# A change to a kernel

A Trainium2 kernel in raw Bass. Each change is traced through the code before it is run; then its result is given, and at the end why.

## The inputs

From the reference program:

~~~python
kernel_name = 'mk_early_fusion_embed_d1_tok_img1024_r4_e29e15'
~~~

The reference program's inputs, by name, type and shape:

~~~text
x: float32 [32, 3, 96, 96]
x_txt: int32 [32, 77]
L0_tok_W: float32 [256, 768]
L0_tok_b: float32 [256]
L0_tok_cls_token: float32 [1, 1, 256]
L0_tok_pos_enc: float32 [1, 37, 256]
L0_txt_tok_emb: float32 [50257, 256]
L0_txt_pos_emb: float32 [5000, 256]
L0_txt_W_in: float32 [4, 1024, 256]
L0_txt_conv_w: float32 [4, 512, 1, 4]
L0_txt_conv_b: float32 [4, 512]
L0_txt_W_B: float32 [4, 64, 512]
L0_txt_W_C: float32 [4, 512, 64]
L0_txt_D_vec: float32 [4, 512]
L0_txt_W_out: float32 [4, 256, 512]
L0_txt_ln_g: float32 [4, 256]
L0_txt_ln_b: float32 [4, 256]
L0_attn_wqk: float32 [256, 128]
L0_attn_bqk: float32 [128]
L0_attn_gamma: float32 [2, 128]
L0_attn_beta: float32 [2, 128]
L0_attn_wv: float32 [256, 256]
L0_attn_bv: float32 [256]
L0_attn_rel_bias: float32 [32]
L0_ffn_w_router: float32 [8, 256]
L0_ffn_w_gate: float32 [8, 512, 256]
L0_ffn_w_up: float32 [8, 512, 256]
L0_ffn_w_down: float32 [8, 256, 512]
L0_ffn_ln_gamma: float32 [256]
L0_ffn_ln_beta: float32 [256]
~~~

## The kernel

This version passes the check below. Parts that the changes do not touch are left out, as marked.

~~~python
from contextlib import ExitStack
import concourse.bass as bass
from concourse import mybir
F32 = mybir.dt.float32
F32R = mybir.dt.float32r
I32 = mybir.dt.int32
U32 = mybir.dt.uint32
ACT = mybir.ActivationFunctionType
ALU = mybir.AluOpType
AX = mybir.AxisListType.X
P = 128
BATCH, TXT, PATCHES = 32, 77, 36
SEQ = 1 + PATCHES + TXT
D = 256
DC = D // P
IN_CH = 768
INNER, STATE, LAYERS = 512, 64, 4
FC = INNER // P
GB = 4
GROUPS = BATCH // GB
STEPS = LAYERS * GROUPS
KEEP = STEPS - GROUPS
GT = GB * TXT
TILE_ROWS = (104, 104, 100)
TILE_AT = (0, 104, 208)
TR = TILE_ROWS[0]
NT = len(TILE_ROWS)
# ... lines 28 to 33 left out
GS = GB * SEQ
EXPERTS, FFN = 8, 512
# ... lines 36 to 44 left out
BIAS_CUT = SEQ // 3
COUNT_STEPS = -(-TOKENS // P)
EPS = 1e-5
DECAY, INP = 0.95, 0.05
# ... lines 49 to 73 left out
        self.eng, self.sem, self.base, self.n, self.per = eng, sem, iteration * per, 0, per
# ... lines 75 to 79 left out
    def wait(self, n):
        self.eng.wait_ge(self.sem, self.base + n)
    def done(self):
        assert self.n == self.per, self.n
def wait(eng, sem, value):
    if not (isinstance(value, int) and value <= 0):
        eng.wait_ge(sem, value)
def settled(eng, sem):
    eng.sem_inc(sem, 1)
# ... lines 89 to 92 left out
def live(step):
    return step is not None
# ... lines 95 to 104 left out
def build(nc, patches, patches_tail, tokens, tok_w, tok_b, cls, pos_enc, tok_emb, pos_emb, w_in, w_b, w_c, w_out,
          small, ln_gb, wqk, wv, bv, rel_bias, w_gate, w_up, w_down, ffn_gb, consts, out):
    ctx = ExitStack()
    with ctx:
        def sb(name, shape, dt=F32):
            return ctx.enter_context(nc.sbuf_tensor(name, shape, dt))
        def sem(name):
            return ctx.enter_context(nc.semaphore(name))
        seq = nc.dram_tensor("seq", (TOKENS, D), F32, kind="Internal").ap()
# ... lines 114 to 140 left out
        def part(arena, cols, shape=None, rows=P):
            v = arena[0:rows, at[0]:at[0] + cols]
            at[0] += cols
            assert at[0] <= arena.shape[1], (at[0], arena.shape)
            return v
        at = [0]
        arena_b = sb("arena_b", [P, 9856])
        at[0] = 0
        u, sg = [], []
        for k in range(2):
            u.append(part(arena_b, FC * GT).rearrange("p (c t) -> p c t", c=FC))
            sg.append(part(arena_b, FC * GT).rearrange("p (c t) -> p c t", c=FC))
        y_full = part(arena_b, FC * GT).rearrange("p (c t) -> p c t", c=FC)
        decay = part(arena_b, GT)
        n = part(arena_b, NT * D, rows=TR).rearrange("p (j d) -> p j d", j=NT)
        stats = part(arena_b, NT * 6, rows=TR).rearrange("p (j s) -> p j s", j=NT)
        mv = part(arena_b, NT * 2, rows=TR).rearrange("p (j s) -> p j s", j=NT)
# ... lines 158 to 183 stand in the diff
            w_hi, w_lo = [], []
            for k in range(2):
# ... lines 186 to 192 stand in the diff
        padbuf = sb("padbuf", [P, EXPERTS + SPARE, ROW])
        at[0] = 0
# ... lines 195 to 199 left out
        H2 = 2 * W_COLS
        h_flat = h_all[:, :, :].rearrange("p b d -> p (b d)")
        at[0] = 0
# ... lines 203 to 209 left out
        at[0] = 0
# ... lines 211 to 228 left out
        before = part(arena_b, GB * 8, rows=SEQ).rearrange("p (k e) -> p k e", k=GB)
# ... lines 230 to 234 left out
        at[0] = 0
# ... lines 236 to 245 left out
        at[0] = 0
# ... lines 247 to 252 left out
        at[0] = 0
# ... lines 254 to 259 left out
        bank = [ctx.enter_context(nc.psum_tensor(f"bank{k}", [P, 512], F32)) for k in range(8)]
        ld_cst = sem("ld_cst")
        ld_text = sem("ld_text")
        ld_text_rest = sem("ld_text_rest")
        ld_layer, split_hi, split_lo = sem("ld_layer"), sem("split_hi"), sem("split_lo")
        split_c_hi, split_c = sem("split_c_hi"), sem("split_c")
# ... lines 266 to 269 left out
        ld_late = sem("ld_late")
        ld_toks = sem("ld_toks")
        ld_pat = [sem(f"ld_pat{k}") for k in range(2)]
        ld_ffn = sem("ld_ffn")
        ld_h = sem("ld_h")
        seq_stored = [sem(f"seq_stored{k}") for k in range(3)]
        posb_ready = sem("posb_ready")
        cls_ready = sem("cls_ready")
        pat_mm = sem("pat_mm")
        pat_ready = sem("pat_ready")
        zeroed = sem("zeroed")
        bias_seq = sem("bias_seq")
        emb_ready = [sem(f"emb_ready{k}") for k in range(2)]
        ident_ready = sem("ident_ready")
        pe_x, act_acc, dve_conv, dve_tap = sem("pe_x"), sem("act_acc"), sem("dve_conv"), sem("dve_tap")
# ... lines 285 to 290 stand in the diff
        pool_ng, rows_kept = sem("pool_ng"), sem("rows_kept")
        dve_passed, pool_passed, sp_passed, act_passed = (
            sem("dve_passed"), sem("pool_passed"), sem("sp_passed"), sem("act_passed"))
# ... lines 294 to 316 left out
        seq_b = seq.rearrange("(b s) d -> b s d", s=SEQ)
        def conv_w(layer, c, tap):
            return SML(W_CONV + (layer * FC + c) * 4 + tap)
        def group_rows(tile, g):
            return tile[:, bass.ds(g * (NT * D), NT * D)].rearrange("p (j d) -> p j d", j=NT)
        ZEROED = 6
        pieces = []
        for j in range(NT):
            t = TILE_AT[j]
            while t < TILE_AT[j] + TILE_ROWS[j]:
                b, p = divmod(t, TXT)
                m = min(TXT - p, TILE_AT[j] + TILE_ROWS[j] - t)
# ... lines 329 to 335 stand in the diff
                             (wc_raw[0:STATE, :], w_c[:, layer]), (wc_raw[STATE:P, :], w_c[:, layer])):
                eng.dma_start(dst, src).then_inc(ld_layer, 16)
        SPLITS = GROUPS - 2
        SPLIT_COLS = W_COLS // SPLITS
        assert SPLIT_COLS * SPLITS == W_COLS
        def split_part(g):
            return bass.ds(g * SPLIT_COLS - 2 * SPLIT_COLS, SPLIT_COLS)
        def in_half(half, layer, d, cut):
            return half[layer % 2][:, d * 2 * INNER + cut.start:d * 2 * INNER + cut.stop]
        def out_half(half, layer, c):
            return half[layer % 2][:, WIN_COLS + c * D:WIN_COLS + (c + 1) * D]
        B_GATE, B_STATE = 2, 5
        x_bank = lambda c: bank[c % 2]
        wc_bank = lambda c: bank[3 + c % 2]
# ... lines 350 to 354 left out
        def _(sp):
# ... lines 356 to 360 left out
            def store_patches(i, k, seqs=PT_SEQS):
                sp.wait_ge(pat_ready, i + 1)
                for q in range(seqs):
                    sp.dma_start(seq_b[bass.ds(i * PT_SEQS + q, 1), 1:1 + PATCHES, :].rearrange("b s d -> (b s) d"),
                                 pat_out[k][q * PATCHES:(q + 1) * PATCHES, :]).then_inc(seq_stored[k], 16)
            with sp.Fori(0, PT_FULL // 2 - 1) as pair:
                for k in range(2):
                    i = pair * 2 + k
                    sp.wait_ge(pat_mm, i + 1)
                    sp.dma_start(pat[k][:, :, :], patches[bass.ds(i + 2, 1)].rearrange("a p c t -> (a p) c t"))\
# ... lines 371 to 374 left out
            store_patches(PT_FULL - 2, 0)
            store_patches(PT_FULL - 1, 1)
# ... lines 377 to 384 stand in the diff
                sp.wait_ge(split_lo, layer * SPLITS)
                sp.wait_ge(split_c, layer)
# ... lines 387 to 397 stand in the diff
                wait(sp, ld_h, g * 16)
# ... lines 399 to 410 stand in the diff
                load_fused(g)
            sp.dma_start(ffn_s, ffn_gb.partition_broadcast(SEQ)).then_inc(ld_late, 16)
            for dst, src in ((wg_s, w_gate), (wu_s, w_up), (wd_s, w_down)):
                sp.dma_start(dst, src).then_inc(ld_ffn, 16)
# ... lines 415 to 418 left out
            for e in range(EXPERTS):
                row = sp.value_load(padrow_i[0:1, e:e + 1], min_val=e * REGION, max_val=e * REGION + TOKENS)
                sp.dma_start(xrows[bass.ds(row, P), :], padbuf[:, e, :]).then_inc(pad_sent, 16)
# ... lines 422 to 426 left out
            def load_block(j, k):
                row = sp.value_load(row_i[0:1, bass.ds(j, 1)], min_val=0, max_val=XROWS - P)
                sp.dma_start(x_g[k], xrows[bass.ds(row, P), :]).then_inc(x_in[k], 16)
# ... lines 430 to 439 left out
            def final_step(g, k):
                if has(g):
                    wait(sp, y_summed, g - 1)
                    settled(sp, sp_passed)
                    sp.dma_start(y12[k], yrows[bass.ds(g * (2 * GS), 2 * GS)]
# ... lines 445 to 448 left out
        def _(act):
            act.dma_start(tokens_s[:, :], tokens).then_inc(ld_toks, 16)
            act.dma_start(tokb, tok_b.partition_broadcast(PT)).then_inc(ld_pos, 16)
            for q in range(PT_SEQS):
                act.dma_start(posb[q * PATCHES:(q + 1) * PATCHES, :], pos_enc[1:1 + PATCHES, :]).then_inc(ld_pos, 16)
            act.dma_start(cls_s, cls.partition_broadcast(BATCH)).then_inc(ld_pos, 16)
            act.dma_start(pos0, pos_enc[0].partition_broadcast(BATCH)).then_inc(ld_pos, 16)
# ... lines 456 to 463 stand in the diff
            act.dma_start(tab_s[:, :], rel_bias.partition_broadcast(SEQ)).then_inc(ld_attn, 16)
            act.dma_start(bv_s, bv.partition_broadcast(SEQ)).then_inc(ld_attn, 16)
            act.wait_ge(ld_cst, 32)
            for k in range(3):
                act.activation(ident_r[:, k * P:(k + 1) * P], ident, ACT.Copy, scale=(0.0, 1.0, 0.0)[k])\
                    .then_inc(ident_ready, 1)
            def xt_copy(t, g, layer, d):
                act.wait_ge(pe_t, t * 2 + (d + 1))
                wait(act, xt_split, t * 2 + (d - 1))
                hi = xt_hi[:, d, bass.ds(g * GT, GT)]
                if layer < 0:
                    act.activation(x_full[d], bank[7 - d][:, 0:GT], ACT.Copy)
                    act.activation(hi, bank[7 - d][:, 0:GT], ACT.Copy).then_inc(act_xt, 1)
                else:
# ... lines 478 to 488 stand in the diff
                act.activation(w_hi[layer % 2][:, part], w_raw[:, part], ACT.Copy).then_inc(split_hi, parts)
            for d in range(DC):
                xt_copy(0, 0, -1, d)
            with act.Fori(1, GROUPS // 2) as g:
                for d in range(DC):
# ... lines 494 to 499 stand in the diff
            def conv_start(s, c):
                act.wait_ge(pe_x, s * FC + c + 1)
                wait(act, dve_c, (s - 2) * FC + c + 1)
                act.activation(u[s % 2][:, c, :], x_bank(c)[:, 0:GT], ACT.Identity,
# ... lines 504 to 509 stand in the diff
                wait(act, dve_y, (s - 2) * FC + c + 1)
                act.activation(sg[s % 2][:, c, :], bank[B_GATE][:, 0:GT], ACT.Silu).then_inc(act_g, 1)
            def upper_half(s, c):
                act.wait_ge(dve_y, s * FC + c + 1)
                wait(act, pe_o, s)
                act.activation(y_hi[:, c, :], y_full[:, c, :], ACT.Copy).then_inc(act_y, 1)
            def upper_state(s):
# ... lines 517 to 526 stand in the diff
                    conv_silu(b, 3)
                if live(a):
                    gate_silu(a, 0)
# ... lines 530 to 563 left out
            def gate_values(g, half):
                act.wait_ge(a_vm, g * 2 + (half + 1))
                wait(act, a_om, g * 2 - 1 + half)
                act.activation(a_v[:, 2 * half:2 * half + 2, :],
                               bank[3][0:SEQ, :].rearrange("p (k d) -> p k d", k=2), ACT.Silu).then_inc(a_vs, 1)
            def attn_step(g, k):
                if has(g):
                    for d in range(DC):
                        act.wait_ge(a_tr, g * 2 + (d + 1))
                        wait(act, a_vm, g * 2)
                        act.activation(a_nt[:, d, :], bank[d][:, 0:GS], ACT.Copy).then_inc(a_trc, 1)
                if has(g - 2):
                    for d in range(DC):
                        act.wait_ge(m_tr, (g - 2) * 2 + (d + 1))
                        wait(act, m_lm, g - 2)
                        act.activation(m_t[:, d, :], bank[(6, 0)[d]][:, 0:GS], ACT.Copy).then_inc(m_trc, 1)
# ... lines 580 to 583 left out
                if has(g):
                    act.wait_ge(a_qkm, g + 1)
                    wait(act, a_qkd, g)
                    act.activation(a_qk, bank[2][:, 0:GS], ACT.Silu, bias=SML(W_QK)).then_inc(a_qks, 1)
# ... lines 588 to 592 left out
                if has(g - 2):
                    act.wait_ge(m_norm, g - 1)
                    act.activation(a_x[k][1][:, :, 0:D], a_x[k][0][:, :, 0:D], ACT.Copy).then_inc(m_row2, 1)
                if has(g):
                    gate_values(g, 0)
                if has(g - 2):
                    act.wait_ge(m_gap, g - 1)
                    act.activation(gap_tanh, gap, ACT.Tanh, scale=0.5).then_inc(m_wt, 1)
# ... lines 601 to 608 left out
            def gate(j):
                act.wait_ge(f_gm, j + 1)
                wait(act, f_hh, j)
                act.activation(f_sg, bank[0][:, :], ACT.Silu).then_inc(f_silu, 1)
            def back_half(j, k):
# ... lines 614 to 616 left out
                act.activation(f_y[k], bank[4 + k][:, 0:D], ACT.Copy, scale=row_wt[:, k:k + 1]).then_inc(f_yc, 1)
# ... lines 618 to 633 left out
            def final_step(g, k):
                if has(g - 2):
                    act.wait_ge(y_done, g - 1)
                    settled(act, act_passed)
                    act.dma_start(out[bass.ds(g * GB - 2 * GB, GB)].rearrange("b s d -> s b d"),
                                  h_all[:, bass.ds(g * GB - 2 * GB, GB), :]).then_inc(out_sent, 16)
                if has(g):
                    act.wait_ge(y_rstd, g + 1)
                    wait(act, y_done, g - 1)
                    for b in range(GB):
                        i = act.activation(y_n[k][:, b, :], y_sum[k][:, b, :], ACT.Identity, bias=y_rs[k][:, 3, b:b + 1],
                                           scale=y_rs[k][:, 0, b:b + 1])
# ... lines 646 to 648 left out
        def _(pool):
            pool.wait_ge(ld_toks, 16)
            for g in range(GROUPS):
                wait(pool, emb_ready[g % 2], g // 2 * (16 * NT))
# ... lines 653 to 666 left out
            def split_weights(layer, part, upto, parts=1):
                pool.wait_ge(split_hi, upto)
# ... lines 669 to 675 stand in the diff
                pool.tensor_scalar(rstd[:, 1, :], mv[:, :, 1], EPS, None, ALU.add).then_inc(pool_var, 1)
                pool.wait_ge(pool_var, s + 1)
                pool.tensor_tensor(rstd[:, 0, :], rstd[:, 1, :], minus_half[0:TR, 0:NT], ALU.pow).then_inc(pool_rstd, 1)
            def lower_half(s, c):
# ... lines 680 to 695 stand in the diff
                if live(t):
# ... lines 697 to 702 stand in the diff
                if turns:
                    lower_turned(t, 0)
                if live(o):
                    lower_half(o, 2)
                    lower_half(o, 3)
                if turns:
# ... lines 709 to 714 stand in the diff
            def rsqrt(mv_, rs, stats_sem, count, chain, rstd_sem):
                pool.wait_ge(stats_sem, count)
                settled(pool, pool_passed)
# ... lines 718 to 723 left out
            def attn_step(g, k):
                if isinstance(g, int) and g == 0:
                    pool.wait_ge(rows_kept, GROUPS)
# ... lines 727 to 754 left out
            def final_step(g, k):
                if has(g):
# ... lines 757 to 766 left out
                    pool.tensor_scalar(rs[:, 3, :], rs[:, 2, :], -1.0, None, ALU.mult).then_inc(y_rstd, 1)
# ... lines 768 to 774 left out
        def _(pe):
            def patch_tile(i, k, m, turn_):
                pe.wait_ge(ld_pat[k], turn_ * 16 + 16)
                wait(pe, pat_ready, i - 1)
                for c in range(IN_CH // P):
                    mm = pe.matmul(bank[k][0:m, 0:D], pat[k][:, c, 0:m], tokw_s[:, c, :], start=(c == 0),
                                   stop=(c == IN_CH // P - 1))
                mm.then_inc(pat_mm, 1)
            def turn_embedding(g):
                for d in range(DC):
                    pe.wait_ge(dve_n, g * NT + NT)
                    wait(pe, act_xt, g * 2 + (d - 1))
                    for j in range(NT):
                        m = TILE_ROWS[j]
                        mm = pe.transpose(bank[7 - d][:, TILE_AT[j]:TILE_AT[j] + m], n[0:m, j, d * P:(d + 1) * P],
                                          ident[0:m, 0:m])
                    mm.then_inc(pe_t, 1)
# ... lines 792 to 798 left out
            with pe.Fori(2, PT_FULL // 2) as pair:
                for k in range(2):
                    turn_embedding(pair * 2 + (k - 2))
                    patch_tile(pair * 2 + k, k, PT, pair)
# ... lines 803 to 809 stand in the diff
                pairs = [(w, x, d) for d in range(DC) for w, x in ((w_hi, xt_hi), (w_lo, xt_hi), (w_hi, xt_lo))]
                for k, (w, x, d) in enumerate(pairs):
                    mm = pe.matmul(out_, in_half(w, layer, d, slice(c * P, (c + 1) * P)), x[:, d, cols],
                                   start=(k == 0), stop=(k == len(pairs) - 1))
                return mm
            def input_chunk(s, c):
                wait(pe, dve_tap, s * FC + c - 1)
                in_product(s, c, x_bank(c)[:, 0:GT]).then_inc(pe_x, 1)
            def gate_chunk(s, c):
                wait(pe, act_g, s * FC + c)
                in_product(s, FC + c, bank[B_GATE][:, 0:GT]).then_inc(pe_g, 1)
            def state_in(s, t):
                if live(t) and t < KEEP:
# ... lines 823 to 841 stand in the diff
                for j in range(NT):
                    tile = bass.ds(s % GROUPS * GT + TILE_AT[j], TILE_ROWS[j])
                    for d in range(DC):
                        for half in (xt_hi, xt_lo):
                            pe.matmul(out_tile(j), half[:, d, tile], ident_r[:, (1 - d) * P:(1 - d) * P + D],
                                      start=(j != 1 and d == 0 and half is xt_hi), stop=False, skip_group_check=True)
            def out_product(s, y, w, c, j, stop=False):
                return pe.matmul(out_tile(j), y[:, c, TILE_AT[j]:TILE_AT[j] + TILE_ROWS[j]], out_half(w, s // GROUPS, c),
                                 start=False, stop=stop, skip_group_check=True)
# ... lines 851 to 856 left out
            def out_lower(s):
                for c in range(FC):
                    pe.wait_ge(pool_y, s * FC + c + 1)
                    for j in range(NT):
                        mm = out_product(s, y_lo, w_hi, c, j, stop=(c == FC - 1))
                mm.then_inc(pe_o, 1)
            def turn(t, d):
# ... lines 864 to 868 left out
                for j in range(NT):
                    m = TILE_ROWS[j]
                    mm = pe.transpose(bank[B_STATE][:, TILE_AT[j]:TILE_AT[j] + m], n[0:m, j, d * P:(d + 1) * P],
                                      ident[0:m, 0:m])
                mm.then_inc(pe_t, 1)
            def text_step(i, a, b, o, t):
# ... lines 875 to 893 left out
                if turns:
                    turn(t, 1)
# ... lines 896 to 903 stand in the diff
                if live(a):
                    input_chunk(a, 3)
# ... lines 906 to 912 left out
            def values(g, half):
                wait(pe, a_vs, g * 2 + half)
                for b in range(2 * half, 2 * half + 2):
# ... lines 916 to 918 left out
                    mm = pe.matmul(bank[3][0:SEQ, (b % 2) * D:(b % 2 + 1) * D], ones[0:1, :], bv_s[0:1, :], start=False,
                                   stop=True)
                mm.then_inc(a_vm, 1)
            def attended(g, half):
# ... lines 923 to 928 left out
                for b in range(2 * half, 2 * half + 2):
                    mm = pe.matmul(bank[(5, 2)[half]][0:SEQ, (b % 2) * D:(b % 2 + 1) * D], a_w[:, b * SEQ:(b + 1) * SEQ],
                                   a_v[:, b, :], start=True, stop=True)
                mm.then_inc(a_om, 1)
            def turn_routed(g, k, d):
# ... lines 934 to 936 left out
                for b in range(GB):
                    mm = pe.transpose(bank[(6, 0)[d]][:, b * SEQ:(b + 1) * SEQ], a_x[k][0][:, b, d * P:(d + 1) * P],
                                      ident[0:SEQ, 0:SEQ])
                mm.then_inc(m_tr, 1)
            def attn_step(g, k):
                if has(g - 1):
                    pe.wait_ge(a_qkd, g)
                    wait(pe, a_sa, g - 1)
                    for b in range(GB):
                        cut = slice(b * SEQ, (b + 1) * SEQ)
                        mm = pe.matmul(bank[4][0:SEQ, cut], a_k[:, cut], a_q[:, cut], start=True, stop=True)
                    mm.then_inc(a_sm, 1)
                if has(g):
                    pe.wait_ge(a_norm, g + 1)
                    for d in range(DC):
                        wait(pe, a_trc, g * 2 + (d - 1))
                        for b in range(GB):
                            mm = pe.transpose(bank[d][:, b * SEQ:(b + 1) * SEQ], a_n[:, b, d * P:(d + 1) * P],
                                              ident[0:SEQ, 0:SEQ])
                        mm.then_inc(a_tr, 1)
                if has(g):
                    pe.wait_ge(a_trc, g * 2 + 2)
                    wait(pe, a_h2, g * 2 - 2)
                    for d in range(DC):
                        mm = pe.matmul(bank[2][:, 0:GS], wqk_s[:, d, :], a_nt[:, d, :], start=(d == 0),
                                       stop=(d == DC - 1))
                    mm.then_inc(a_qkm, 1)
# ... lines 964 to 968 left out
                if has(g - 2):
                    pe.wait_ge(m_trc, (g - 2) * 2 + 2)
                    wait(pe, m_slot, g - 2)
                    for b in range(GB):
                        for d in range(DC):
                            at_ = W_R + d * EXPERTS
                            mm = pe.matmul(bank[7][0:SEQ, b * 8:(b + 1) * 8], m_t[:, d, b * SEQ:(b + 1) * SEQ],
                                           sml[:, at_:at_ + EXPERTS], start=(d == 0), stop=(d == DC - 1))
                    mm.then_inc(m_lm, 1)
# ... lines 978 to 993 left out
            def turn_block(j, k, turn_):
                pe.wait_ge(x_in[k], turn_ * 16 + 16)
                wait(pe, f_trc, j)
                for d in range(DC):
                    mm = pe.transpose(bank[2][:, d * P:(d + 1) * P], x_g[k][:, d * P:(d + 1) * P], ident)
                mm.then_inc(f_tr, 1)
            def gate_up(j, k):
                e = pe.value_load(expert_i[0:1, bass.ds(j, 1)], min_val=0, max_val=EXPERTS - 1)
                pe.wait_ge(f_trc, j + 1)
                for q, w, sig, free in ((0, wg_s, f_gm, f_silu), (1, wu_s, f_um, f_hh)):
                    wait(pe, free, j)
                    for d in range(DC):
                        mm = pe.matmul(bank[q][:, :], x_gt[k][:, d, :], w[:, d, bass.ds(e * FFN, FFN)], start=(d == 0),
                                       stop=(d == DC - 1))
                    mm.then_inc(sig, 1)
            def turn_hidden(j, k):
                pe.wait_ge(f_hh, j + 1)
                wait(pe, f_htc, j)
                for c in range(FC):
                    mm = pe.transpose(bank[3][:, c * P:(c + 1) * P], f_h[:, c * P:(c + 1) * P], ident)
                mm.then_inc(f_hm, 1)
            def down(j, k):
# ... lines 1016 to 1018 left out
                for c in range(FC):
                    mm = pe.matmul(bank[4 + k][:, 0:D], f_ht[k][:, c, :], wd_s[:, c, bass.ds(e * D, D)], start=(c == 0),
                                   stop=(c == FC - 1))
                mm.then_inc(f_dm, 1)
# ... lines 1023 to 1041 left out
        def _(dve):
# ... lines 1043 to 1046 left out
            def patch_tile(i, k, m, turn_):
                dve.wait_ge(pat_mm, i + 1)
                wait(dve, seq_stored[k], turn_ * (16 * PT_SEQS))
                dve.tensor_tensor(pat_out[k][0:m, :], bank[k][0:m, 0:D], posb[0:m, :], ALU.add).then_inc(pat_ready, 1)
            def embed(g, k, turn_):
                rows = group_rows(xtok, g)
                dve.wait_ge(emb_ready[k], turn_ * (16 * NT) + 16 * NT)
# ... lines 1054 to 1064 left out
            def bias_part(third):
                c = bias_chain
                cut = slice(third * BIAS_CUT, (third + 1) * BIAS_CUT)
# ... lines 1068 to 1072 left out
                else:
                    dve.wait_ge(ld_attn, 64)
                    dve.wait_ge(dve_n, GROUPS * NT)
# ... lines 1076 to 1088 left out
            dve.wait_ge(ld_txt_pos, 16 * PIECES)
# ... lines 1090 to 1094 left out
            with dve.Fori(2, PT_FULL // 2) as pair:
# ... lines 1096 to 1099 left out
            bias_part(0)
            patch_tile(PT_FULL - 1, 1, PT, PT_FULL // 2 - 1)
# ... lines 1102 to 1111 stand in the diff
                for tap in which:
                    if tap == 2:
# ... lines 1114 to 1117 left out
                    dve.scalar_tensor_tensor(acc[:, :, back_:TXT], x[:, :, 0:TXT - back_], conv_w(s // GROUPS, c, tap),
                                             acc[:, :, back_:TXT], ALU.mult, ALU.add)\
                        .then_inc(dve_conv if tap else dve_tap, 1)
            def skip(s, c):
                dve.wait_ge(pe_c, s * FC + c + 1)
                y1 = wc_bank(c)[:, 0:GT]
                dve.scalar_tensor_tensor(y1, u[s % 2][:, c, :], SML(W_D + s // GROUPS * FC + c), y1, ALU.mult, ALU.add)\
                    .then_inc(dve_c, 1)
            def gated(s, c):
# ... lines 1127 to 1129 left out
                dve.tensor_tensor(y_full[:, c, :], wc_bank(c)[:, 0:GT], sg[s % 2][:, c, :], ALU.mult).then_inc(dve_y, 1)
            def scan(s):
                dve.wait_ge(pe_b, s + 1)
# ... lines 1133 to 1140 stand in the diff
                for j in range(NT):
                    dve.bn_stats(stats[0:TILE_ROWS[j], j, :], out_tile(j)).then_inc(dve_bn, 1)
            def row_moments(s):
                wait(dve, pool_rstd, s)
                for j in range(NT):
                    m = TILE_ROWS[j]
                    dve.wait_ge(dve_bn, s * NT + j + 1)
                    last = dve.bn_aggr(mv[0:m, j, :], stats[0:m, j, :])
                last.then_inc(dve_stats, 1)
            def row_norm(t):
# ... lines 1151 to 1153 left out
                wait(dve, pool_ng, t - KEEP)
                for j in range(NT):
                    m = TILE_ROWS[j]
                    last = dve.tensor_scalar(n[0:m, j, :], out_tile(j), mv[0:m, j, 0:1], rstd[0:m, 0, j:j + 1],
                                             ALU.subtract, ALU.mult)
                last.then_inc(rows_n, 1)
            def text_step(i, a, b, o, t):
# ... lines 1161 to 1187 left out
                if live(a):
                    taps(a, 1, (1, 0))
# ... lines 1190 to 1195 stand in the diff
                if live(o):
                    row_stats(o)
# ... lines 1198 to 1203 left out
            rows_of = lambda g: h_all[:, bass.ds(g * GB, GB), :]
            def norm_stats(src, st, mv_, chain, stats_sem):
# ... lines 1206 to 1227 left out
            def scale_scores(g):
# ... lines 1229 to 1231 left out
                dve.scalar_tensor_tensor(v3(a_arg), v3(bank[4][0:SEQ, 0:GS]), 1.0 / (SEQ * LAP_STD), wide(bias_t[:, :]),
                                         ALU.mult, ALU.add).then_inc(a_rec, 1)
# ... lines 1234 to 1238 left out
                dve.tensor_tensor(v3(a_rc), v3(a_rc), wide(causal), ALU.mult).then_inc(a_rec, 1)
            def weigh(g):
                dve.wait_ge(a_er, g + 1)
                dve.wait_ge(a_rec, g * 3 + 3)
                dve.tensor_tensor(a_w, a_w, a_rc, ALU.mult).then_inc(a_at, 1)
            def add_attended(g, half):
                dve.wait_ge(a_om, g * 2 + (half + 1))
# ... lines 1246 to 1260 left out
            def choose(g, chain):
# ... lines 1262 to 1272 left out
                dve.tensor_tensor(gap, top[:, :, 0], top[:, :, 1], ALU.subtract).then_inc(m_gap, 1)
# ... lines 1274 to 1289 left out
            def place_rows(g, k, chain):
# ... lines 1291 to 1302 left out
                toks = cst[0:SEQ, bass.ds(g * GB + C_TOK, GB)]
# ... lines 1304 to 1306 left out
                for r in range(2):
                    i = dve.tensor_scalar(a_x[k][r][:, :, D + 1], gap_tanh, 0.5 - r, 0.5, ALU.mult, ALU.add)
                i.then_inc(m_slot, 1)
                chain.done()
            def attn_step(g, k):
                if has(g - 1):
                    scale_scores(g - 1)
                    weigh(g - 1)
                if has(g + 1):
                    norm_ahead(g + 1)
# ... lines 1317 to 1326 left out
                    norm_ahead_stats(g + 2)
                if isinstance(g, int) and g == 1:
# ... lines 1329 to 1335 stand in the diff
            norm_ahead(0)
            norm_ahead_stats(1)
            group_steps(dve, attn_step, GROUPS // 2 - 2)
# ... lines 1339 to 1372 left out
            def hidden(j, k):
# ... lines 1374 to 1376 left out
                dve.tensor_tensor(f_h, bank[1][:, :], f_sg, ALU.mult).then_inc(f_hh, 1)
# ... lines 1378 to 1410 left out
            dve.wait_ge(h2b, BATCH)
# ... lines 1412 to 1440 left out
    rows = lambda w, chunks: w.reshape(chunks, P, -1).transpose(1, 0, 2)
# ... lines 1442 to 1482 left out
~~~

## The check

Each version is built for the chip and then run in the instruction-level simulator with its race detector on. The run must end, and the outputs must be finite and agree with the reference within bounds. A version can fail by a data race, a semaphore race, a deadlock, NaN or inf, wrong values, a read of memory that it has not written, or a refusal by the build. The simulator fills memory that was never written with NaN and refuses most reads of bytes that still belong to an earlier tile. The race detector takes semaphore waits and drains, with what follows from them, as order. Queue order serves between TensorE's matmuls and transposes, except in the row-tile case below; on another engine it does not order a compute instruction's write after an earlier compute instruction's read, whatever the distance. It also counts as data races, when nothing orders them, two engines on one PSUM bank and 32-partition quadrant, reads included; two matmuls from different row tiles of one tiling mode into one bank and quadrant; and two Pool instructions in which different Q7 cores both read or both write the same 16 partitions, the cores being counted from each operand's start partition. A wait on an engine's compute instruction covers its earlier compute instructions. Most reads of SBUF or PSUM bytes last written under another tensor's name are refused, padding included.

## Change 1, to the kernel above

~~~diff
--- before.py
+++ after.py
@@ -158,26 +158,33 @@
         rstd = part(arena_b, 2 * NT, rows=TR).rearrange("p (k j) -> p k j", k=2)
         x_full = [part(arena_b, GT) for _ in range(DC)]
         pos_s = arena_b[0:TR, at[0]:at[0] + NT * D].rearrange("p (j d) -> p j d", j=NT)
+        kept = [arena_b[0:TR, at[0] + k * NT * D:at[0] + (k + 1) * NT * D].rearrange("p (j d) -> p j d", j=NT)
+                for k in range(2)]
+        assert at[0] + 2 * NT * D <= arena_b.shape[1]
         one_hot = part(arena_b, BIAS_CUT * 32, rows=SEQ).rearrange("p (i b) -> p i b", b=32)
         tokens_s = sb("tokens_s", [TR, GROUPS * NT], I32)
         with ExitStack() as text_memory:
             def text_sb(name, shape, dt=F32):
                 return text_memory.enter_context(nc.sbuf_tensor(name, shape, dt))
-            TEXT_COLS = GROUPS * NT * D + LAYERS * FC * P + 2 * D
+            TEXT_COLS = LAYERS * FC * P // 2 + 2 * D
             text_a = text_sb("text_a", [P, TEXT_COLS])
             at[0] = 0
-            xtok = part(text_a, GROUPS * NT * D, rows=TR)
-            wb_s = part(text_a, LAYERS * FC * P).rearrange("p (l c n) -> p l c n", l=LAYERS, c=FC)
+            wb_s = part(text_a, LAYERS * FC * STATE).rearrange("p (l c n) -> p l c n", l=LAYERS, c=FC)
             gb_s = part(text_a, 2 * D, rows=TR).rearrange("p (s d) -> p s d", s=2)
             xt_hi = text_sb("xt_hi", [P, DC, BATCH * TXT], F32R)
             xt_lo = text_sb("xt_lo", [P, DC, BATCH * TXT], F32R)
             hs_halves = text_sb("hs_halves", [P, 2, GT], F32R)
-            hs_hi, hs_lo = hs_halves[:, 0, :], hs_halves[0:STATE, 1, :]
-            wc_halves = [text_sb(f"wc_halves{k}", [P, INNER], F32R) for k in range(2)]
+            hs_hi, hs_low = hs_halves[:, 0, :], hs_halves[:, 1, :]
+            wb_halves = text_sb("wb_halves", [P, LAYERS * FC, 2, STATE], F32R)
+            wc_halves = [text_sb(f"wc_halves{k}", [P, 2, INNER], F32R) for k in range(2)]
             wc_raw = text_sb("wc_raw", [P, INNER])
+            ident_r = text_sb("ident_r", [P, 3 * P], F32R)
+            with ExitStack() as embed_memory:
+                xtok = embed_memory.enter_context(nc.sbuf_tensor("xtok", [TR, GROUPS * NT * D], F32))
             y_hi = text_sb("y_hi", [P, FC, GT], F32R)
             y_lo = text_sb("y_lo", [P, FC, GT], F32R)
-            ident_r = text_sb("ident_r", [P, 3 * P], F32R)
+            u_halves = [text_sb(f"u_halves{k}", [P, 2, FC, GT], F32R) for k in range(2)]
+            assert GROUPS * NT * D <= 6 * FC * GT
             WIN_COLS, WOUT_COLS = DC * 2 * INNER, FC * D
             W_COLS = WIN_COLS + WOUT_COLS
             w_raw = text_sb("w_raw", [P, W_COLS])
@@ -186,7 +193,8 @@
                 w_hi.append(text_sb(f"w_hi{k}", [P, W_COLS], F32R))
                 w_lo.append(text_sb(f"w_lo{k}", [P, W_COLS], F32R))
         FFN_COLS = DC * EXPERTS * FFN * 2 + FC * EXPERTS * D + 2 * D
-        BEFORE_HALVES = TEXT_COLS + 2 * DC * BATCH * TXT + 2 * GT + 3 * INNER + 2 * FC * GT + 3 * P + W_COLS
+        BEFORE_HALVES = (TEXT_COLS + 2 * DC * BATCH * TXT + 2 * GT + LAYERS * FC * P + 5 * INNER + 6 * FC * GT + 3 * P
+                         + W_COLS)
         assert FFN_COLS <= BEFORE_HALVES
         arena_a = sb("arena_a", [P, BEFORE_HALVES])
         h_all = sb("h_all", [SEQ, BATCH, D])
@@ -285,6 +293,7 @@
         pe_g, act_g, act_u = sem("pe_g"), sem("act_g"), sem("act_u")
         pe_b, dve_scan, act_hs, dve_hs = sem("pe_b"), sem("dve_scan"), sem("act_hs"), sem("dve_hs")
         pe_c, dve_c, dve_y = sem("pe_c"), sem("dve_c"), sem("dve_y")
+        act_uh, pool_ul, act_wb, dve_wb = sem("act_uh"), sem("pool_ul"), sem("act_wb"), sem("dve_wb")
         act_y, pool_y, pe_o = sem("act_y"), sem("pool_y"), sem("pe_o")
         dve_bn, dve_stats, pool_var, pool_rstd = sem("dve_bn"), sem("dve_stats"), sem("pool_var"), sem("pool_rstd")
         dve_n, rows_n, pe_t, act_xt = sem("dve_n"), sem("rows_n"), sem("pe_t"), sem("act_xt")
@@ -329,7 +338,6 @@
                 pieces.append((j, t - TILE_AT[j], m, b, p))
                 t += m
         PIECES = len(pieces)
-        text_weights = ((wb_s[:, :, :, 0:STATE], w_b), (wb_s[:, :, :, STATE:P], w_b))
         def load_layer(eng, layer):
             for dst, src in ((w_raw[:, 0:WIN_COLS].rearrange("p (c n) -> p c n", c=DC), w_in[:, layer]),
                              (w_raw[:, WIN_COLS:].rearrange("p (c n) -> p c n", c=FC), w_out[:, layer]),
@@ -377,8 +385,7 @@
             store_patches(PT_FULL, 0, PT_TAIL // PATCHES)
             sp.wait_ge(cls_ready, 1)
             sp.dma_start(seq_b[:, 0, :], cls_s).then_inc(seq_stored[1], 16)
-            for dst, src in text_weights:
-                sp.dma_start(dst[:, 1:LAYERS], src[:, 1:LAYERS]).then_inc(ld_text_rest, 16)
+            sp.dma_start(wb_s[:, 1:LAYERS], w_b[:, 1:LAYERS]).then_inc(ld_text_rest, 16)
             sp.wait_ge(seq_stored[0], 16 * (PT_SEQS * (PT_FULL // 2) + PT_TAIL // PATCHES))
             sp.wait_ge(seq_stored[1], 16 * (PT_SEQS * (PT_FULL // 2) + 1))
             for layer in range(1, LAYERS):
@@ -387,11 +394,10 @@
                 load_layer(sp, layer)
             def store_text(g):
                 sp.wait_ge(rows_kept, g + 1)
-                settled(sp, sp_passed)
-                rows = group_rows(xtok, g)
+                rows = kept[g % 2]
                 for j, r0, m, b, p in pieces:
-                    sp.dma_start(seq_b[bass.ds(g * GB + b, 1), 1 + PATCHES + p:1 + PATCHES + p + m, :]
-                                 .rearrange("b s d -> (b s) d"), rows[r0:r0 + m, j, :]).then_inc(seq_stored[2], 16)
+                    sp.dma_start(seq_b[g * GB + b, 1 + PATCHES + p:1 + PATCHES + p + m, :], rows[r0:r0 + m, j, :])\
+                        .then_inc(seq_stored[2], 16)
             def load_fused(g):
                 sp.wait_ge(seq_stored[2], g * (16 * PIECES) + 16 * PIECES)
                 settled(sp, sp_passed)
@@ -399,12 +405,10 @@
                 settled(sp, sp_passed)
                 sp.dma_start(h_all[:, bass.ds(g * GB, GB), :],
                              seq_b[bass.ds(g * GB, GB)].rearrange("b s d -> s b d")).then_inc(ld_h, 16)
-            store_text(0)
-            load_fused(0)
-            with sp.Fori(1, GROUPS // 2) as g:
+            for g in range(GROUPS // 2):
                 store_text(g)
                 load_fused(g)
-            with sp.Fori(GROUPS // 2, GROUPS) as g:
+            for g in range(GROUPS // 2, GROUPS):
                 store_text(g)
             sp.wait_ge(seq_stored[2], 16 * PIECES * GROUPS)
             with sp.Fori(GROUPS // 2, GROUPS) as g:
@@ -456,8 +460,7 @@
             for j, r0, m, b, p in pieces:
                 act.dma_start(pos_s[r0:r0 + m, j, :], pos_emb[p:p + m, :]).then_inc(ld_txt_pos, 16)
             load_layer(act, 0)
-            for dst, src in text_weights:
-                act.dma_start(dst[:, 0:1], src[:, 0:1]).then_inc(ld_text, 16)
+            act.dma_start(wb_s[:, 0:1], w_b[:, 0:1]).then_inc(ld_text, 16)
             act.dma_start(gb_s[:, :, :], ln_gb[LAYERS - 1].partition_broadcast(TR)).then_inc(ld_text, 16)
             act.dma_start(wqk_s[:, :, :], wqk).then_inc(ld_attn, 16)
             act.dma_start(wv_s[:, :, :], wv).then_inc(ld_attn, 16)
@@ -478,11 +481,16 @@
                     gain, bias = (SML(W_LN + (layer * DC + d) * 2 + k) for k in range(2))
                     act.activation(x_full[d], bank[B_STATE][:, 0:GT], ACT.Identity, bias=bias, scale=gain)
                     act.activation(hi, bank[B_STATE][:, 0:GT], ACT.Identity, bias=bias, scale=gain).then_inc(act_xt, 1)
+            def split_w_b(first, last):
+                cut = slice(first * FC, last * FC)
+                act.activation(wb_halves[:, cut, 0, :], wb_s[:, first:last].rearrange("p l c n -> p (l c) n"), ACT.Copy)\
+                    .then_inc(act_wb, 1)
             def split_w_c(layer):
                 act.wait_ge(ld_layer, 64 * (layer + 1))
                 if layer >= 2:
                     act.wait_ge(pe_c, (layer - 1) * GROUPS * FC)
-                act.activation(wc_halves[layer % 2][:, :], wc_raw[:, :], ACT.Copy, scale=INP).then_inc(split_c_hi, 1)
+                for k in range(2):
+                    act.activation(wc_halves[layer % 2][:, k, :], wc_raw[:, :], ACT.Copy, scale=INP).then_inc(split_c_hi, 1)
             def split_weights(layer, part, parts=1):
                 if layer >= 2:
                     act.wait_ge(pe_o, (layer - 1) * GROUPS)
@@ -494,6 +502,8 @@
                     xt_copy(g, g, -1, d)
             split_w_c(0)
             split_weights(0, slice(0, W_COLS), SPLITS)
+            act.wait_ge(ld_text, 32)
+            split_w_b(0, 1)
             with act.Fori(GROUPS // 2, GROUPS) as g:
                 for d in range(DC):
                     xt_copy(g, g, -1, d)
@@ -504,6 +514,8 @@
                                bias=SML(W_CB + s // GROUPS * FC + c), scale=conv_w(s // GROUPS, c, 3)).then_inc(act_acc, 1)
             def conv_silu(s, c):
                 act.wait_ge(dve_tap, s * FC + c + 1)
+                wait(act, pe_b, s - 1)
+                act.activation(u_halves[s % 2][:, 0, c, :], u[s % 2][:, c, :], ACT.Silu).then_inc(act_uh, 1)
                 act.activation(u[s % 2][:, c, :], u[s % 2][:, c, :], ACT.Silu).then_inc(act_u, 1)
             def gate_silu(s, c):
                 act.wait_ge(pe_g, s * FC + c + 1)
@@ -517,10 +529,14 @@
                 act.wait_ge(dve_scan, s + 1)
                 wait(act, pe_c, s * FC)
                 act.activation(hs_hi, bank[B_STATE][:, 0:GT], ACT.Copy).then_inc(act_hs, 1)
+                act.activation(hs_low[0:STATE, :], bank[B_STATE][0:STATE, 0:GT], ACT.Copy).then_inc(act_hs, 1)
             def turned(t, d):
                 xt_copy(t + GROUPS, t % GROUPS, t // GROUPS, d)
             def text_step(i, a, b, o, t):
                 turns = live(t) and t < KEEP
+                if i == 2:
+                    act.wait_ge(ld_text_rest, 16)
+                    split_w_b(1, LAYERS)
                 if live(a):
                     conv_start(a, 0)
                 if live(b):
@@ -669,7 +685,7 @@
                 pool.tensor_tensor(w_lo[layer % 2][:, part], w_raw[:, part], w_hi[layer % 2][:, part].bitcast(F32),
                                    ALU.subtract).then_inc(split_lo, parts)
             split_weights(0, slice(0, W_COLS), SPLITS, SPLITS)
-            pool.wait_ge(ld_text, 48)
+            pool.wait_ge(ld_text, 32)
             def row_scale(s):
                 pool.wait_ge(dve_stats, s + 1)
                 wait(pool, rows_n, s)
@@ -680,16 +696,22 @@
                 pool.wait_ge(act_y, s * FC + c + 1)
                 pool.tensor_tensor(y_lo[:, c, :], y_full[:, c, :], y_hi[:, c, :].bitcast(F32), ALU.subtract)\
                     .then_inc(pool_y, 1)
+            def lower_u(s, c):
+                pool.wait_ge(act_u, s * FC + c + 1)
+                pool.tensor_tensor(u_halves[s % 2][:, 1, c, :], u[s % 2][:, c, :], u_halves[s % 2][:, 0, c, :].bitcast(F32),
+                                   ALU.subtract).then_inc(pool_ul, 1)
             def lower_turned(t, d):
                 pool.wait_ge(act_xt, (t + GROUPS) * DC + d + 1)
                 cols = bass.ds(t % GROUPS * GT, GT)
                 pool.tensor_tensor(xt_lo[:, d, cols], x_full[d], xt_hi[:, d, cols].bitcast(F32), ALU.subtract)\
                     .then_inc(xt_split, 1)
             def keep_rows(t):
-                rows = group_rows(xtok, t % GROUPS)
+                g = t - KEEP
+                rows = kept[g % 2]
                 pool.wait_ge(rows_n, t + 1)
+                wait(pool, seq_stored[2], 16 * PIECES * (g - 1))
                 pool.tensor_tensor(rows, n, gb_s[:, 0:1, :].broadcast_to([TR, NT, D]), ALU.mult).then_inc(pool_ng, 1)
-                pool.wait_ge(pool_ng, t - KEEP + 1)
+                pool.wait_ge(pool_ng, g + 1)
                 pool.tensor_tensor(rows, rows, gb_s[:, 1:2, :].broadcast_to([TR, NT, D]), ALU.add).then_inc(rows_kept, 1)
             def text_step(i, a, b, o, t):
                 turns = live(t) and t < KEEP
@@ -697,6 +719,8 @@
                     row_scale(t)
                 if i == STEPS + 2:
                     norm_ahead(0)
+                if live(b):
+                    lower_u(b, 3)
                 if live(o):
                     lower_half(o, 0)
                     lower_half(o, 1)
@@ -709,6 +733,9 @@
                     lower_turned(t, 1)
                 elif live(t):
                     keep_rows(t)
+                if live(a):
+                    for c in range(FC - 1):
+                        lower_u(a, c)
                 if live(a) and a < KEEP and a % GROUPS >= 2:
                     layer = a // GROUPS + 1
                     split_weights(layer, split_part(a % GROUPS), layer * SPLITS + a % GROUPS - 1)
@@ -803,7 +830,6 @@
             patch_tile(PT_FULL, 0, PT_TAIL, PT_FULL // 2)
             pe.wait_ge(pat_ready, PT_FULL + 1)
             pe.wait_ge(act_xt, 2 * GROUPS)
-            pe.wait_ge(ld_text, 48)
             pe.wait_ge(ident_ready, 3)
             def in_product(s, c, out_):
                 layer, cols = s // GROUPS, slice(s % GROUPS * GT, (s % GROUPS + 1) * GT)
@@ -823,19 +849,25 @@
                     pe.wait_ge(act_xt, (t + GROUPS) * DC + 2)
                 wait(pe, dve_hs, s)
                 for c in range(FC):
-                    pe.wait_ge(act_u, s * FC + c + 1)
-                    mm = pe.matmul(bank[B_STATE][:, 0:GT], wb_s[:, s // GROUPS, c, :], u[s % 2][:, c, :],
-                                   start=(c == 0), stop=(c == FC - 1))
+                    w = wb_halves[:, s // GROUPS * FC + c, :, :].rearrange("p k n -> p (k n)")
+                    pe.wait_ge(act_uh, s * FC + c + 1)
+                    pe.matmul(bank[B_STATE][:, 0:GT], w, u_halves[s % 2][:, 0, c, :], start=(c == 0), stop=(c == FC - 1),
+                              skip_group_check=True)
+                for c in range(FC):
+                    w = wb_halves[:, s // GROUPS * FC + c, 0, :]
+                    pe.wait_ge(pool_ul, s * FC + c + 1)
+                    mm = pe.matmul(bank[B_STATE][0:STATE, 0:GT], w, u_halves[s % 2][:, 1, c, :], start=False,
+                                   stop=(c == FC - 1), skip_group_check=True)
                 mm.then_inc(pe_b, 1)
             def state_out(s, chunks):
                 wc = wc_halves[s // GROUPS % 2]
-                pe.wait_ge(act_hs, s + 1)
+                pe.wait_ge(act_hs, 2 * s + 2)
                 for c in chunks:
                     wait(pe, dve_y, s * FC + c - 1)
-                    pe.matmul(wc_bank(c)[:, 0:GT], wc[:, c * P:(c + 1) * P], hs_hi, start=True, stop=False)
+                    pe.matmul(wc_bank(c)[:, 0:GT], wc[:, 0, c * P:(c + 1) * P], hs_hi, start=True, stop=False)
                 pe.wait_ge(dve_hs, s + 1)
                 for c in chunks:
-                    pe.matmul(wc_bank(c)[:, 0:GT], wc[0:STATE, c * P:(c + 1) * P], hs_lo, start=False, stop=True)\
+                    pe.matmul(wc_bank(c)[:, 0:GT], wc[:, 1, c * P:(c + 1) * P], hs_low, start=False, stop=True)\
                         .then_inc(pe_c, 1)
             def residual(s):
                 wait(pe, rows_n, s)
@@ -896,8 +928,8 @@
                 if live(o):
                     out_upper(o)
                 if live(b):
-                    if b == GROUPS:
-                        pe.wait_ge(ld_text_rest, 32)
+                    if b in (0, GROUPS):
+                        pe.wait_ge(dve_wb, b // GROUPS + 1)
                     state_in(b, t)
                 if live(o):
                     out_lower(o)
@@ -1102,10 +1134,15 @@
             patch_tile(PT_FULL, 0, PT_TAIL, PT_FULL // 2)
             dve.wait_ge(zeroed, ZEROED)
             def split_w_c(layer):
-                dve.wait_ge(split_c_hi, layer + 1)
-                low = wc_halves[layer % 2][STATE:P, :]
-                dve.scalar_tensor_tensor(low, wc_raw[STATE:P, :], INP, low.bitcast(F32), ALU.mult, ALU.subtract)\
+                dve.wait_ge(split_c_hi, 2 * layer + 2)
+                low = wc_halves[layer % 2][0:STATE, 1, :]
+                dve.scalar_tensor_tensor(low, wc_raw[0:STATE, :], INP, low.bitcast(F32), ALU.mult, ALU.subtract)\
                     .then_inc(split_c, 1)
+            def split_w_b(first, last, k):
+                cut = slice(first * FC, last * FC)
+                dve.wait_ge(act_wb, k + 1)
+                dve.tensor_tensor(wb_halves[:, cut, 1, :], wb_s[:, first:last].rearrange("p l c n -> p (l c) n"),
+                                  wb_halves[:, cut, 0, :].bitcast(F32), ALU.subtract).then_inc(dve_wb, 1)
             def taps(s, c, which=(2, 1, 0)):
                 acc = u[s % 2][:, c, :].rearrange("p (b t) -> p b t", b=GB)
                 x = x_bank(c)[:, 0:GT].rearrange("p (b t) -> p b t", b=GB)
@@ -1133,8 +1170,8 @@
                 state = bank[B_STATE][:, 0:GT]
                 dve.tensor_tensor_scan(state, decay, state, 0.0, ALU.mult, ALU.add).then_inc(dve_scan, 1)
             def lower_state(s):
-                dve.wait_ge(act_hs, s + 1)
-                dve.tensor_tensor(hs_lo, bank[B_STATE][0:STATE, 0:GT], hs_hi[0:STATE, :].bitcast(F32), ALU.subtract)\
+                dve.wait_ge(act_hs, 2 * s + 2)
+                dve.tensor_tensor(hs_low[STATE:P, :], bank[B_STATE][0:STATE, 0:GT], hs_hi[0:STATE, :].bitcast(F32), ALU.subtract)\
                     .then_inc(dve_hs, 1)
             def row_stats(s):
                 dve.wait_ge(pe_o, s + 1)
@@ -1190,6 +1227,8 @@
                     taps(a, 2)
                 if i < 2:
                     bias_part(i + 1)
+                if i in (0, 2):
+                    split_w_b(*((0, 1, 0) if i == 0 else (1, LAYERS, 1)))
                 if live(b):
                     scan(b)
                     lower_state(b)
@@ -1329,7 +1368,7 @@
                     dve.wait_ge(pad_zero, 1)
                     dve.tensor_copy(padbuf[:, :, D], cst[:, C_PADDEST:C_PADDEST + EXPERTS + SPARE])\
                         .then_inc(pad_ready, 1)
-                    dve.wait_ge(rows_kept, GROUPS)
+                    dve.wait_ge(seq_stored[2], 16 * PIECES * GROUPS)
                 if has(g - 1):
                     routed_norm(g - 1, 1 - k)
             text_iterations(text_step)
~~~

### Trace

1. Hunks in order.
 - Views: `kept[0..1]` over `arena_b` at the `pos_s`/`one_hot` place; `wb_s` halved; `xtok` its own tensor in a nested stack, released before `y_hi`, `y_lo`, `u_halves`.
 - New `wb_halves`, `wc_halves` with a second plane, `hs_low` over 128 partitions; `BEFORE_HALVES` enlarged.
 - Semaphores `act_uh`, `pool_ul`, `act_wb`, `dve_wb`.
 - SP: one `w_b` DMA for the rest; `store_text` from `kept[g % 2]` without `settled`; python loops.
 - ACT: one `w_b` load, `split_w_b`, two-plane `split_w_c`, two activations in `conv_silu`, a second in `upper_state`.
 - Pool: `ld_text` 32, `lower_u`, `keep_rows` into `kept` with a `seq_stored[2]` wait.
 - PE: `state_in` in split halves, `state_out` with `hs_low`, `dve_wb` waits.
 - : `split_w_c`, `split_w_b`, `lower_state`, and a wait changed from `rows_kept` to `seq_stored[2]`.

2. `kept` extent. Columns before it: five FC*GT blocks 5·1232 = 6160, decay 308, n 768, stats 18, mv 6, rstd 6, x_full 616, total 7882. Two slots of 768 end at 9418, under 9856. One_hot ends at 7882+1216 = 9098. `kept` keeps the name `arena_b`; it is first written by `keep_rows` at t = KEEP = 24, after `rows_n`, a DVE increment behind that engine's `bias_part` calls. The overlay closes.

3. `xtok` overlay. 8·3·256 = 6144 columns against 6·1232 = 7392. Does the first writer of `u_halves` follow the embedding reads? `conv_silu(0, c)` needs `dve_tap`, which needs `pe_x`. PE enters the text part behind `pe.wait_ge(act_xt, 2 * GROUPS)`, which needs transposes of all groups, which need `dve_n`. The old readers are finished, and `u_halves` is written by ACT and Pool before PE reads it.

4. Weight halves arithmetic. `wb_halves[:, idx, :, :]` flattens to 128 columns, hi then lo. With u_hi, partitions 0-63 get hi·hi and 64-127 get lo·hi; the later product adds hi·u_lo to 0-63, `start=False`. The scan is linear per partition, so the true state is the sum of both halves. In `state_out`, plane 0 is the high C weight on all rows, against `hs_hi`. Plane 1 has the low C weight in rows 0-63 (from `split_w_c` on DVE) and the high weight in 64-127; `hs_low` has the rounded state in rows 0-63 and the residue in 64-127. The products are the intended ones.

5. Load counts. `ld_text` now gets `w_b` layer 0 and `gb_s`, 32, matching Pool and ACT. `ld_text_rest` gets 16, matching `act.wait_ge(ld_text_rest, 16)`. `act_wb` is 1 then 2; DVE waits k+1 = 1 and 2; PE waits `dve_wb` 1 at b = 0 and 2 at b = 8. All agree.

6. State counts. `act_hs` rises by 2 per step; waits are 2s+2 in both readers, s = 0 gives 2, s = 31 gives 64. `hs_low[0:64]` is written behind `wait(act, pe_c, s * FC)`, so step s-1's matmuls have finished; DVE writes rows 64-127 behind that chain. The DVE operands both start at partition 0, one PSUM and one SBUF, which is legal. `split_c_hi` rises 2 per layer, DVE waits 2·layer+2. These close.

7. `u_halves` reuse. At s = 2, `wait(act, pe_b, 1)` covers `state_in(0)`, the last reader of slot 0; Pool's low plane follows `act_u`. At s = 31, `pe_b` 30 covers s = 29. `conv_start(s+2)` rewrites `u` behind `dve_c`, which follows `pe_c`, `act_hs`, `pe_b`, `pool_ul`. Pool's read is covered.

8. Neighbours on ACT inside `conv_silu`:
`act.activation(u_halves[s % 2][:, 0, c, :], u[s % 2][:, c, :], ACT.Silu).then_inc(act_uh, 1)`
`act.activation(u[s % 2][:, c, :], u[s % 2][:, c, :], ACT.Silu).then_inc(act_u, 1)`.
The first reads `u[s%2][:, c, :]`; the second writes the same 308 columns on 128 partitions. Is there an order between that read and that write? The waits, `dve_tap` and `pe_b`, stand before the first instruction. Nothing stands between the two; `act_uh` is waited on only by PE. The check says that on an engine other than TensorE, queue order does not order a write after an earlier read. At s = 0, c = 0 the pair already stands so: read of columns 0-307 of `u[0]`, then the in-place write. The old form had a single in-place activation and no such pair. The same pair repeats for all 32·4 chunks. This is an unordered write after read on SBUF.

9. Is it excused by ScalarE's queue? The Trainium skill's PSUM page calls ScalarE's queue strict FIFO, but that concerns issue; the check's rule asks for a wait or drain. Elsewhere the kernel does put a wait before such rewriting: `pool.wait_ge(pool_ng, g + 1)` stands between the two Pool instructions of `keep_rows`. So the suspicion stands.

10. `keep_rows` slot reuse. Pool at g waits `seq_stored[2]` ≥ 16·PIECES·(g-1). For g = 2, groups 0 is required; SP had waited out group 0 in `load_fused(0)` before issuing group 1, and group 1's stores may be in flight, but the count had already been met. For g = 6 the wait is 16·PIECES·5. SP issues group 4, then group 5 once `rows_kept` reaches 6, with no wait on group 4's stores. Group 5's increments can then fill the count while a group 4 store is still reading `kept[0]`. The Trainium skill's DMA page warns of exactly two in-flight DMAs sharing a semaphore. This is a second, later fault, a semaphore race at t = 30.

11. The final `dve.wait_ge(seq_stored[2], 16 * PIECES * GROUPS)` asks for the whole total, so it can be met only once all stores land. It closes.

12. Weighing. The `conv_silu` pair is unordered on every schedule, from the first text step at s = 0, long before the shared-semaphore wait at g = 6. Values as traced in step 4 agree, and no cyclic wait appeared. The forecast is a data race on `u[0]`, between the two ScalarE activations, met first.

Verdict before the run: it fails with a data race (chance of passing: 6 in 100).

### Result

The version failed with a semaphore race.

~~~text
SemaphoreRace: Pool (I-3938) waits for semaphore $121 seq_stored2 >= 480, which can be met by SP (I-224) (incremented it to 400), SP (I-225) (incremented it to 416), SP (I-226) (incremented it to 432), SP (I-227) (incremented it to 448), SP (I-228) (incremented it to 464), SP (I-229) (incremented it to 480) and also by SP (I-231) (incremented it to 496), SP (I-232) (incremented it to 512), SP (I-233) (incremented it to 528), SP (I-234) (incremented it to 544), SP (I-235) (incremented it to 560), SP (I-236) (incremented it to 576): on hardware the wait may pass after either.
~~~

## Trying a fix

Step 10 found it: 480 is 16·6·5, the Pool wait in `keep_rows` at g = 6; SP reaches 480 with group 4, while group 5 supplies 496 to 576. Group 5 must follow group 4's completion. Step 8's read-then-write pair gets a wait too.

~~~diff
--- before.py
+++ after.py
@@ -410,4 +410,5 @@
                 load_fused(g)
             for g in range(GROUPS // 2, GROUPS):
+                sp.wait_ge(seq_stored[2], 16 * PIECES * g)
                 store_text(g)
             sp.wait_ge(seq_stored[2], 16 * PIECES * GROUPS)
@@ -517,4 +518,5 @@
                 wait(act, pe_b, s - 1)
                 act.activation(u_halves[s % 2][:, 0, c, :], u[s % 2][:, c, :], ACT.Silu).then_inc(act_uh, 1)
+                act.wait_ge(act_uh, s * FC + c + 1)
                 act.activation(u[s % 2][:, c, :], u[s % 2][:, c, :], ACT.Silu).then_inc(act_u, 1)
             def gate_silu(s, c):
~~~

SP's new wait asks for everything issued so far, so group 5's increments come after those that Pool counts at 480, and group 6's after 576. It depends only on stores already issued, so it adds no cycle. The `act_uh` wait orders the in-place write of `u` after the read, with a count that rises once per chunk. The main risk is reuse of `kept` columns in left-out attention lines. Chance of passing: 74 in 100.

The patched version failed with a data race.

~~~text
RaceCondition: Single-core race (core 0)
WRITE(arena_b) without proper synchronization with prior op READ(arena_b) that updates seq_stored2 to 752, but this WRITE only waited on seq_stored2 >= 576. The prior op is SDMA packets on HWDGE queue of SP (qSPDynamicHW) engines 0 (#110 on engine 0).
Prior Instruction I-253 :  SP DMACopy out=[dt.float32@seq_set+898816:[[256, 23], [1, 256]]] in=[dt.float32@arena_b_set+9162:[[9856, 23], [1, 256]]] queue=qSPDynamicHW mode=Copy oob_is_err=True cce_op=AluOpType.bypass single_packet=False ant_dge_precooked=True  update:S[seq_stored2]+=16
Current Instruction I-13080 : DVE BNStats out=[dt.float32@arena_b_set+9368:[[9856, 114], [1, 6]]] in=[dt.float32@h_all_set:[[8192, 114], [1, 256]]]  update:S[m_bn]++1
~~~

### A second try, on top of the first

The semaphore race is gone; the first patch held and a fault it hid now shows. I-253 is a group 7 store: 752 is 672 + 80, its fifth piece. It reads `kept[1]`, tile 2, from column 7882 + 768 + 512 = 9162 through 9417. I-13080 writes columns 9368 to 9373 of `arena_b`, where attention likely lays its statistics, and is ordered only after 576, the count Pool awaited in the last `keep_rows`. It reads the first sequence of `h_all` and raises `m_bn`, so it is likely the routed statistics of group 0, computed at step 1 above the wait that the change moved to `seq_stored[2]`. That wait stands too low for stores reading `kept`. It has to come before group 0's scores, which precede those statistics.

~~~diff
--- before.py
+++ after.py
@@ -1351,4 +1351,6 @@
                 chain.done()
             def attn_step(g, k):
+                if isinstance(g, int) and g == 1:
+                    dve.wait_ge(seq_stored[2], 16 * PIECES * GROUPS)
                 if has(g - 1):
                     scale_scores(g - 1)
@@ -1371,5 +1373,4 @@
                     dve.tensor_copy(padbuf[:, :, D], cst[:, C_PADDEST:C_PADDEST + EXPERTS + SPARE])\
                         .then_inc(pad_ready, 1)
-                    dve.wait_ge(seq_stored[2], 16 * PIECES * GROUPS)
                 if has(g - 1):
                     routed_norm(g - 1, 1 - k)
~~~

The wait for 768 now precedes every DVE write of step 1, and later users of its results inherit the order. The last stores need only `rows_kept` from the text part, which DVE has already left, so no cycle should arise. What remains open is a write into the `kept` columns on another engine that does not follow DVE's step 1; step 0 writes ran without a report before I-13080, which makes that less likely. Chance of passing: 77 in 100.

The patched version passed the check.

The last run confirms both orders together: the count and the late stores. It was not run on a chip. The patch cures both faults and gives up overlap between the stores of neighbouring groups from group 4 on, and that of group 0's scores with the last stores. The need of the `act_uh` wait is unproven: the first run reported nothing on that pair without it. "It has to come before group 0's scores" is too strong: preceding the write suffices. Placing that write at step 1 guessed at left-out lines.

## Why change 1 failed

When DMAs raise one semaphore, an increment that a wait did not count, and that the waiting engine has not already waited for, is safe only when it is ordered after the wait or after the increments that the wait counted. The rule is the check's, and the Trainium skill's DMA page gives the ground: DMAs in flight on one semaphore can fill each other's count. Before the change `rows = group_rows(xtok, g)` gave each group rows of its own, so Pool needed no such wait. Groups 0 to 3 stay safe because `load_fused(g)` waits for each.

The second rule: a compute engine may rewrite bytes that a DMA reads only behind that DMA's completion. The stores used to read `xtok`, outside `arena_b`, so attention's writes to `arena_b` needed no wait for them. Once they read `kept`, attention's first write over bytes that a group 7 store reads needs the full count before it.

A chip would be exposed: an early pass lets Pool overwrite `kept[0]` while a group 4 store still reads it (not run).

The trace in hindsight. Step 10 had the first fault, with the right mechanism. Step 12's forecast of a data race met first is false: it ranked this fault below the pair in steps 8 and 9, `act.activation(u_halves[s % 2][:, 0, c, :], u[s % 2][:, c, :], ACT.Silu)` followed by the in-place `Silu`, called unordered on every schedule.

No run reported that pair. The first run went through that pair from s = 0 on, with no wait between the two and without a report, before it stopped at the semaphore race; the first patch then put a wait between them. The parallel in step 9 is false: in `keep_rows` the wait on `pool_ng` stands between a write of `rows` and a read of it, not between a read and a later write.

Step 10 stopped at g = 6; at g = 7 the wait for 576 has the same shape with groups 5 and 6 (not run).

"The overlay closes" in step 2 is false. It compared `kept` with earlier users of the columns and not with attention, which comes later. Step 11 closed the final wait by its total and did not ask what DVE writes above it. Step 3 tested only `u_halves` although `y_hi` and `y_lo` also lie over `xtok`.

To carry over. When a change reuses a buffer slot behind a running count of DMA completions, check for each trip that the next slot's DMAs on that semaphore cannot be issued before that count is met; otherwise their increments can satisfy it. Check also that the last trip's DMAs have completed before a compute engine writes the same bytes in a later phase.
